# A change to a kernel

A Trainium2 kernel in Tile for eight cores. Each change is traced through the code before it is run; then its result is given, and at the end why.

## The inputs

From the reference program:

~~~python
kernel_name = 'mk_flamingo_gated_d1_seqx_r2_dc914b'
~~~

The reference program's inputs, by name, type and shape, before any split over the cores:

~~~text
x: bfloat16 [4, 2048, 512]
ctx_768: bfloat16 [4, 154, 384]
g_xattn: bfloat16 [1]
g_ffn: bfloat16 [1]
L0_xattn_Wq: bfloat16 [512, 1024]
L0_xattn_Wk: bfloat16 [384, 1024]
L0_xattn_Wv: bfloat16 [384, 1024]
L0_xattn_Wo: bfloat16 [1024, 512]
L0_xattn_bo: bfloat16 [512]
L0_ffn_router_w: bfloat16 [512, 8]
L0_ffn_w1: bfloat16 [8, 512, 2048]
L0_ffn_w2: bfloat16 [8, 2048, 512]
~~~

## The kernel

This version passes the check below. Parts that the changes do not touch are left out, as marked.

~~~python
from contextlib import ExitStack
from concourse import mybir, bass
ALU = mybir.AluOpType
ACT = mybir.ActivationFunctionType
AX = mybir.AxisListType
ENG = mybir.EngineType
BF = mybir.dt.bfloat16
F32 = mybir.dt.float32
I32 = mybir.dt.int32
PSUM = bass.MemoryType.PSUM
NT = 8
D = 512
H = 16
KEYS = 154
REM = KEYS - 128
TE = 4
RW = 516
GROUPS = [list(range(8))]
REACH = 60.0
def input_shard_spec():
    eight = ("core_a", "core_b", "hbm")
    return {
        "x": (("core_a", "core_b"), "hbm", None),
        "ctx_768": (("core_a", "core_b"), None, None),
        "L0_ffn_w1": (eight, None, None),
        "L0_ffn_w2": (eight, None, None),
    }
def kernel(tc, ins, outs):
    with tc.manual_schedule():
        _body(tc, ins, outs)
def _body(tc, ins, outs):
    nc = tc.nc
    x = ins["x"][:].rearrange("b s d -> (b s) d")
    ctx = ins["ctx_768"][:].rearrange("b s d -> (b s) d")
    wq, wk, wv, wo = (ins["L0_xattn_W" + c][:] for c in "qkvo")
    bo = ins["L0_xattn_bo"][:]
    rw = ins["L0_ffn_router_w"][:]
    w1 = ins["L0_ffn_w1"][:].rearrange("e d f -> (e d) f")
    w2 = ins["L0_ffn_w2"][:].rearrange("e f d -> (e f) d")
    out = outs[0][:].rearrange("b s d -> (b s) d")
    ag = nc.dram_tensor("ag_rows", [NT * 8 * 128, RW], BF)
    agt = ag[:].rearrange("(t r p) d -> p r t d", t=NT, r=8)
    es = ExitStack()
    const = es.enter_context(tc.tile_pool(name="const", bufs=1))
    work = es.enter_context(tc.tile_pool(name="work", bufs=2))
    early_cm = tc.tile_pool(name="early", bufs=1)
    early = early_cm.__enter__()
    pick_e = const.tile([128, 8, TE], BF, name="pick_e")
    pick_l = const.tile([128, 8, NT - TE], BF, name="pick_l")
    xt = early.tile([128, NT, D], BF, name="xt")
    ctx_s = early.tile([128, 2, 384], BF, name="ctx_s")
    wk_s = early.tile([128, 3, 1024], BF, name="wk_s")
    wq_s = early.tile([128, 4, 1024], BF, name="wq_s")
    wv_s = early.tile([128, 3, 1024], BF, name="wv_s")
    gx = early.tile([128, 2], BF, name="gx")
    bo_s = early.tile([128, D], BF, name="bo_s")
    rw_s = early.tile([128, 4, 8], BF, name="rw_s")
    wo_s = const.tile([128, 8, D], BF, name="wo_s")
    w1_s = const.tile([128, 4, 2048], BF, name="w1_s")
    w2_s = const.tile([128, 16, D], BF, name="w2_s")
    xv = x.rearrange("(t p) d -> p t d", p=128)
    wqv = wq.rearrange("(k p) n -> p k n", p=128)
    nc.scalar.preload_act_table_set("natural_log_exp_and_others")
    diff = early.tile([128, 128], BF, name="diff")
    nc.gpsimd.iota(diff[:], pattern=[[1, 128]], base=0, channel_multiplier=-1,
                   allow_small_or_imprecise_dtypes=True)
    nc.sync.dma_start(out=ctx_s[:, 0], in_=ctx[0:128])
    nc.scalar.dma_start(out=xt[:, 0:2], in_=xv[:, 0:2])
    nc.sync.dma_start(out=ctx_s[0:REM, 1], in_=ctx[128:KEYS])
    nc.sync.dma_start(out=wk_s[:], in_=wk.rearrange("(k p) n -> p k n", p=128))
    nc.sync.dma_start(out=xt[:, 2:4], in_=xv[:, 2:4])
    nc.sync.dma_start(out=wq_s[:, :, 0:512], in_=wqv[:, :, 0:512])
    nc.sync.dma_start(out=wq_s[:, :, 512:1024], in_=wqv[:, :, 512:1024])
    nc.sync.dma_start(out=xt[:, 4:8], in_=xv[:, 4:8])
    nc.sync.dma_start(out=wv_s[:], in_=wv.rearrange("(k p) n -> p k n", p=128))
    nc.sync.dma_start(out=wo_s[:], in_=wo.rearrange("(k p) n -> p k n", p=128))
    nc.sync.dma_start(out=w1_s[:], in_=w1.rearrange("(k p) f -> p k f", p=128))
    nc.sync.dma_start(out=w2_s[:], in_=w2.rearrange("(k p) d -> p k d", p=128))
    eps = const.tile([128, 1], F32, name="eps")
    nc.gpsimd.memset(eps[:], 1e-5)
    ident = const.tile([128, 128], BF, name="ident")
    nc.vector.tensor_scalar(ident[:], diff[:], 0.0, None, ALU.is_equal)
    kr = const.tile([128, 8, 64], BF, name="kr")
    nc.gpsimd.memset(kr[:], 0.0)
    nc.gpsimd.dma_start(out=gx[:, 0:1], in_=ins["g_xattn"][:].rearrange("(o f) -> o f", o=1).to_broadcast([128, 1]))
    nc.gpsimd.dma_start(out=gx[:, 1:2], in_=ins["g_ffn"][:].rearrange("(o f) -> o f", o=1).to_broadcast([128, 1]))
    nc.gpsimd.dma_start(out=bo_s[:], in_=bo.rearrange("(o d) -> o d", o=1).to_broadcast([128, D]))
    nc.gpsimd.dma_start(out=rw_s[:], in_=rw.rearrange("(k p) e -> p k e", p=128))
    ones = const.tile([128, 128], BF, name="ones")
    nc.gpsimd.memset(ones[:], 1.0)
    vr = const.tile([128, 4, 4, 65], BF, name="vr")
    nc.gpsimd.memset(vr[:], 0.0)
    for j in range(4):
        nc.gpsimd.memset(vr[32 * j:32 * j + REM, :, j, 64:65], 1.0)
    vm = const.tile([128, H, 65], BF, name="vm")
    nc.gpsimd.memset(vm[:, :, 64:65], 1.0)
    halves = early.tile([128, 2], BF, name="halves")
    nc.gpsimd.memset(halves[:], 0.0)
    nc.gpsimd.memset(halves[0:64, 0:1], 1.0)
    nc.gpsimd.memset(halves[64:128, 1:2], 1.0)
    big = early.tile([128, 2], BF, name="big")
    nc.gpsimd.memset(big[:], 0.0)
    nmt = const.tile([128, NT * 128], BF, name="nmt")
    nc.gpsimd.memset(nmt[:], 0.0)
    bo_t = early.tile([128, D], F32, name="bo_t")
    ht = early.tile([128, 4, NT * 128], BF, name="ht")
    xb = const.tile([128, NT, D], F32, name="xb")
    qt = const.tile([128, 8, NT * 128], BF, name="qt")
    kt = const.tile([128, 8, KEYS], BF, name="kt")
    ctxt = early.tile([128, 3, KEYS], BF, name="ctxt")
    x1 = [const.tile([128, D], BF, name=f"x1_{t}") for t in range(NT)]
    auxb = const.tile([128, NT, 4], BF, name="auxb")
    pick = const.tile([128, NT], BF, name="pick")
    mk_e = const.tile([128, 8, NT], BF, name="mk_e")
    nc.gpsimd.memset(mk_e[:], 0.0)
    es1 = ExitStack()
    cc = es1.enter_context(tc.collective(replica_groups=GROUPS, shared_outs=[ag[:], pick_e[:], pick_l[:]], sems=4))
    s_pick, s_row = (cc.sems[0], cc.sems[1]), (cc.sems[2], cc.sems[3])
    def rstd_of(mv, rstd, tag):
        n = mv.shape[1]
        ln = work.tile([128, n, 1], F32, name="ln", tag="ln" + tag)
        nc.scalar.activation(ln[:], mv[:, :, 1:2], ACT.Ln, bias=eps[:])
        nc.scalar.activation(rstd, ln[:], ACT.Exp, scale=-0.5)
    def moments(src, mv, tag):
        st = work.tile([128, 6], F32, name="st", tag="st" + tag, bufs=4)
        nc.vector.bn_stats(st[:], src)
        nc.vector.bn_aggr(mv, st[:])
    psa = ExitStack()
    ps1 = psa.enter_context(tc.tile_pool(name="ps_one", bufs=2, space=PSUM))
    pss = psa.enter_context(tc.tile_pool(name="ps_s", bufs=2, space=PSUM))
    pst = psa.enter_context(tc.tile_pool(name="ps_st", bufs=2, space=PSUM))
    mv1 = early.tile([128, NT, 2], F32, name="mv1")
    rs1 = early.tile([128, NT, 1], F32, name="rs1")
    hbs = {}
    def norm_stats(t0):
        for t in range(t0, t0 + 2):
            moments(xt[:, t], mv1[:, t], "a")
        rstd_of(mv1[:, t0:t0 + 2], rs1[:, t0:t0 + 2], "a")
    def norm_apply(t):
        hb = early.tile([128, D], BF, name="hb", bufs=4)
        nc.vector.tensor_scalar(hb[:], xt[:, t], mv1[:, t, 0:1], rs1[:, t], ALU.subtract, ALU.mult)
        hbs[t] = hb
    def norm_turn(t):
        tp = ps1.tile([128, 4, 128], BF, name="tp", tag="one")
        for k in range(4):
            nc.tensor.transpose(tp[:, k], hbs[t][:, k * 128:(k + 1) * 128], ident[:])
        nc.vector.tensor_copy(ht[:, :, t * 128:(t + 1) * 128], tp[:])
    def queries(ch, m, copy):
        qp = ps1.tile([128, D], F32, name="qp", tag="one")
        for k in range(4):
            nc.tensor.matmul(qp[:], lhsT=wq_s[:, k, m * 128:(m + 1) * 128],
                             rhs=ht[:, k, ch * 512:(ch + 1) * 512], start=(k == 0), stop=(k == 3))
        copy(qt[:, m, ch * 512:(ch + 1) * 512], qp[:])
    def keys(m0, n):
        kp = pst.tile([128, n, KEYS], F32, name="kp", tag="st")
        for m in range(m0, m0 + n):
            for k in range(3):
                nc.tensor.matmul(kp[:, m - m0], lhsT=wk_s[:, k, m * 128:(m + 1) * 128], rhs=ctxt[:, k],
                                 start=(k == 0), stop=(k == 2))
        nc.scalar.copy(kt[:, m0:m0 + n], kp[:])
        nc.gpsimd.tensor_copy(kr[0:64, m0:m0 + n, 0:REM], kt[0:64, m0:m0 + n, 128:KEYS])
        nc.gpsimd.tensor_copy(kr[64:128, m0:m0 + n, 32:32 + REM], kt[64:128, m0:m0 + n, 128:KEYS])
    def vals(c):
        vp = pst.tile([128, 2, D], F32, name="vp", tag="st")
        for k in range(3):
            nc.tensor.matmul(vp[:, 0], lhsT=ctxt[:, k, 0:128], rhs=wv_s[:, k, c * 512:(c + 1) * 512],
                             start=(k == 0), stop=(k == 2))
        for k in range(3):
            for j in range(4):
                nc.tensor.matmul(vp[32 * j:32 * j + REM, 1], lhsT=ctxt[:, k, 128:KEYS],
                                 rhs=wv_s[:, k, c * 512:(c + 1) * 512], start=(k == 0), stop=(k == 2),
                                 tile_position=(0, 32 * j))
        nc.scalar.copy(vm[:, 8 * c:8 * c + 8, 0:64], vp[:, 0].rearrange("p (h d) -> p h d", d=64))
        for j in range(4):
            nc.scalar.copy(
                vr[32 * j:32 * j + REM, 2 * c:2 * c + 2, j, 0:64],
                vp[32 * j:32 * j + REM, 1].rearrange("p (g j d) -> p g j d", g=2, j=4)[:, :, j])
    gram = pss.tile([128, 8, 64], F32, name="gram", tag="sp")
    gs = early.tile([128, 8, 64], BF, name="gs")
    ku = early.tile([128, 8, KEYS], BF, name="ku")
    def gram_of(m):
        for k in range(4):
            for b in range(2):
                w = wq_s[:, k, (2 * m + b) * 64:(2 * m + b + 1) * 64]
                nc.tensor.matmul(gram[64 * b:64 * b + 64, m], lhsT=w, rhs=w, start=(k == 0), stop=(k == 3))
    def gram_keys(m0, n):
        up = pst.tile([128, n, KEYS], F32, name="up", tag="st")
        for m in range(m0, m0 + n):
            for b in range(2):
                r = slice(64 * b, 64 * b + 64)
                nc.tensor.matmul(up[r, m - m0], lhsT=gs[r, m], rhs=kt[r, m], start=True, stop=True)
        nc.vector.tensor_tensor(ku[:, m0:m0 + n], up[:], kt[:, m0:m0 + n], ALU.mult)
    def lengths():
        sq = pst.tile([128, 2, 8, 2], F32, name="sq", tag="st")
        for m in range(8):
            nc.tensor.matmul(sq[:, 0, m], lhsT=ku[:, m, 0:128], rhs=halves[:], start=True, stop=True)
            nc.tensor.matmul(sq[0:REM, 1, m], lhsT=ku[:, m, 128:KEYS], rhs=halves[:], start=True, stop=True)
        nc.vector.tensor_reduce(big[:, 0:1], sq[:, 0].rearrange("p m b -> p (m b)"), AX.X, ALU.max)
        nc.vector.tensor_reduce(big[0:REM, 1:2], sq[0:REM, 1].rearrange("p m b -> p (m b)"), AX.X, ALU.max)
    wide = const.tile([1, 1], I32, name="wide")
    def compare():
        bt = pst.tile([1, 2, 128], BF, name="bt", tag="st")
        for i in range(2):
            nc.tensor.transpose(bt[:, i], big[:, i:i + 1], ident[:])
        top = early.tile([1, 1], F32, name="top")
        nc.vector.tensor_reduce(top[:], bt[:].rearrange("o i p -> o (i p)"), AX.X, ALU.max)
        nc.vector.tensor_single_scalar(wide[:], top[:], (REACH * 8.0) ** 2 / D, op=ALU.is_ge)
    norm_stats(0)
    for k in range(3):
        cp = ps1.tile([128, KEYS], BF, name="cp", tag="one")
        nc.tensor.transpose(cp[:, 0:128], ctx_s[:, 0, k * 128:(k + 1) * 128], ident[:])
        nc.tensor.transpose(cp[:, 128:KEYS], ctx_s[0:REM, 1, k * 128:(k + 1) * 128], ident[0:REM, 0:REM])
        nc.vector.tensor_copy(ctxt[:, k], cp[:])
    norm_apply(0)
    norm_apply(1)
    keys(0, 3)
    norm_turn(0)
    norm_turn(1)
    norm_stats(2)
    keys(3, 3)
    norm_apply(2)
    norm_apply(3)
    keys(6, 2)
    norm_turn(2)
    norm_turn(3)
    queries(0, 0, nc.scalar.copy)
    queries(0, 1, nc.scalar.copy)
    norm_stats(4)
    for m in range(4):
        gram_of(m)
    queries(0, 2, nc.scalar.copy)
    queries(0, 3, nc.scalar.copy)
    norm_apply(4)
    norm_apply(5)
    for m in range(4, 8):
        gram_of(m)
    nc.scalar.copy(gs[:], gram[:])
    queries(0, 4, nc.scalar.copy)
    norm_stats(6)
    queries(0, 5, nc.scalar.copy)
    gram_keys(0, 3)
    norm_turn(4)
    norm_apply(6)
    norm_apply(7)
    gram_keys(3, 3)
    queries(0, 6, nc.scalar.copy)
    gram_keys(6, 2)
    norm_turn(5)
    queries(0, 7, nc.scalar.copy)
    lengths()
    norm_turn(6)
    norm_turn(7)
    vals(0)
    compare()
    flag = nc.values_load(wide[:], engines=[ENG.PE, ENG.DVE], min_val=0, max_val=1)
    vals(1)
    slot_f = const.tile([128, 768], F32, name="slot_f")
    slot_b = const.tile([64, 256], BF, name="slot_b")
    slotp = const.tile([128, NT], F32, name="slotp")
    erev = const.tile([128, 4, 8], F32, name="erev")
# ... lines 261 to 268 left out
    ci = const.tile([128, 4], I32, name="ci")
    nc.gpsimd.iota(ci[:, 0:1], pattern=[[0, 1]], base=0, channel_multiplier=1)
    sel_m = const.tile([128, 8, 128], BF, name="sel_m")
    nc.gpsimd.tensor_scalar(
        sel_m[0:64], ident[0:64, 0:16:2].unsqueeze(2).to_broadcast([64, 8, 128]), -1.0, None, ALU.mult)
    nc.gpsimd.tensor_scalar(
        sel_m[64:128], ident[64:128, 65:80:2].unsqueeze(2).to_broadcast([64, 8, 128]), -1.0, None, ALU.mult)
    sel_r = const.tile([128, 8, 2, 32], BF, name="sel_r")
    nc.gpsimd.memset(sel_r[:], 0.0)
    nc.gpsimd.tensor_scalar(
        sel_r[0:64, :, :, 0:REM],
        ident[0:64, 0:16].rearrange("p (a b) -> p a b", b=2).unsqueeze(3).to_broadcast([64, 8, 2, REM]),
        -1.0, None, ALU.mult)
    nm = const.tile([128, 128], BF, name="nm")
    def row_max(t):
        tsl = slice(t * 128, (t + 1) * 128)
        nc.vector.memset(nm[:], 0.0)
        for h0, n in ((0, 6), (6, 6), (12, 4)):
            sp = pst.tile([128, 2, 512], F32, name="sp", tag="st")
            for i in range(n):
                h = h0 + i
                b, j = i % 2, i // 2
                r = 64 * (h % 2)
                nc.tensor.matmul(sp[:, b, j * KEYS:(j + 1) * KEYS], lhsT=qt[r:r + 64, h // 2, tsl],
                                 rhs=kt[r:r + 64, h // 2], start=True, stop=True)
            nc.vector.tensor_reduce(
                nm[:, h0:h0 + n].rearrange("p (j b) -> p b j", b=2),
                sp[:, :, 0:(n // 2) * KEYS].rearrange("p b (j s) -> p b j s", s=KEYS),
                AX.X, ALU.max)
        nc.vector.tensor_copy(nm[:, 64:80], nm[:, 0:16])
        np_ = ps1.tile([128, 128], BF, name="np_", tag="one")
        nc.tensor.transpose(np_[:], nm[:], ident[:])
        nc.vector.tensor_copy(nmt[:, tsl], np_[:])
    def guard(ch):
        with tc.If(flag > 0):
            for t in range(4 * ch, 4 * ch + 4):
                row_max(t)
    pt = [[None] * 8, [None] * 8]
    pr = [[None] * 2, [None] * 2]
    pools = {}
    def probs(ch, j):
        csl = slice(ch * 512, (ch + 1) * 512)
        sp = pst.tile([128, 2, 512], F32, name="stp", tag="st")
        for b in range(2):
            r = 64 * b
            nc.tensor.matmul(sp[:, b], lhsT=kt[r:r + 64, j, 0:128], rhs=qt[r:r + 64, j, csl],
                             start=True, stop=False)
        for b in range(2):
# ... lines 317 to 319 left out
        p = pools["att"].tile([128, 2, 512], BF, name="pt", bufs=16)
        nc.scalar.activation(p[:], sp[:], ACT.Exp, scale=0.125)
        pt[ch][j] = p
    def probs_rem(ch, gg):
        csl = slice(ch * 512, (ch + 1) * 512)
        sp = pst.tile([128, 2, 512], F32, name="srp", tag="st")
        for i in range(2):
            for b in range(2):
                pair = 2 * (2 * gg + i) + b
                nc.tensor.matmul(sp[64 * b:64 * b + 64, i], lhsT=kr[:, pair], rhs=qt[:, pair, csl],
                                 start=True, stop=False)
            for b in range(2):
# ... lines 332 to 334 left out
        p = pools["att"].tile([128, 2, 512], BF, name="pr", bufs=4)
        nc.scalar.activation(p[:], sp[:], ACT.Exp, scale=0.125)
        pr[ch][gg] = p
    o_sb, ots, x1ts, sts = {}, {}, {}, {}
    def values(t, pool, tag, g0, n):
        ch = t // 4
        lsl = slice((t % 4) * 128, (t % 4 + 1) * 128)
        if g0 == 0:
            o_sb[t] = pools["att"].tile([128, H, 64], BF, name="o_s", bufs=2)
        av = pool.tile([128, n, 512], F32, name="av", tag=tag)
        for i in range(n):
            g = g0 + i
            nc.tensor.matmul(av[:, i, 0:260], lhsT=pr[ch][g // 2][:, g % 2, lsl],
                             rhs=vr[:, g].rearrange("p j d -> p (j d)"), start=True, stop=False,
                             skip_group_check=True)
# ... lines 350 to 354 left out
        rec = work.tile([128, n, 4, 1], F32, name="rec")
# ... lines 356 to 359 left out
    def turn(t, op_):
        for m in range(8):
            nc.tensor.transpose(op_[:, m], o_sb[t][:, 2 * m:2 * m + 2].rearrange("p h d -> p (h d)"), ident[:])
        ot = pools["att"].tile([128, 8, 128], BF, name="ot", bufs=2)
        nc.scalar.copy(ot[:], op_[:])
        ots[t] = ot
    def project(t, hook=lambda m: None):
        wp = ps1.tile([128, D], F32, name="wp", tag="one")
        for m in range(8):
            nc.tensor.matmul(wp[:], lhsT=ots[t][:, m], rhs=wo_s[:, m], start=(m == 0), stop=(m == 7))
            hook(m)
        nc.vector.scalar_tensor_tensor(x1[t][:], wp[:], tg[:, 0:1], xb[:, t], ALU.mult, ALU.add)
    row_inc = [0, 0]
    def send_row(t):
        row_inc[t >= TE] += cc.remote_dma_broadcast_einops(
            agt[:, :, t, 0:D], x1[t][:], remote_sem=s_row[t >= TE], repeat="R p f -> S p R f")
    def spread(t):
        moments(x1[t][:], mv2[:, t], "b")
    def scale(t):
        rstd_of(mv2[:, t:t + 1], aux[:, t:t + 1, 2:3], "b")
    mv2 = const.tile([128, NT, 2], F32, name="mv2")
    aux = const.tile([128, NT, 4], F32, name="aux")
    lg = const.tile([128, NT, 8], F32, name="lg")
    nc.gpsimd.memset(auxb[:], 0.0)
    def turn_x1(t, xp):
        for k in range(4):
            nc.tensor.transpose(xp[:, k], x1[t][:, k * 128:(k + 1) * 128], ident[:])
        x1t = pools["att"].tile([128, 4, 128], BF, name="x1t", bufs=2)
        nc.scalar.copy(x1t[:], xp[:])
        x1ts[t] = x1t
    def route(t):
        lp = ps1.tile([128, 8], F32, name="lp", tag="one")
        for q in range(8):
            nc.tensor.matmul(lp[:], lhsT=x1ts[t][:, q % 4], rhs=rwh[:, q // 4, q % 4],
                             start=(q == 0), stop=(q == 7))
        nc.vector.tensor_scalar(lg[:, t], lp[:], aux[:, t, 2:3], None, ALU.mult)
    def choose(t0, n, pick_in, sem):
        ts = slice(t0, t0 + n)
        lm = work.tile([128, n, 1], F32, name="lm")
        nc.vector.tensor_reduce(lm[:], lg[:, ts], AX.X, ALU.max)
        ld = work.tile([128, n, 8], F32, name="ld")
        nc.vector.tensor_tensor(ld[:], lg[:, ts], lm[:].to_broadcast([128, n, 8]), ALU.subtract)
        eq = work.tile([128, n, 8], F32, name="eq")
        nc.vector.scalar_tensor_tensor(eq[:], ld[:], 0.0, erev[:, 0:n], ALU.is_ge, ALU.mult)
        nc.vector.tensor_reduce(pick[:, ts].unsqueeze(2), eq[:], AX.X, ALU.max)
        ex = work.tile([128, n, 8], F32, name="ex")
        nc.scalar.activation(ex[:], ld[:], ACT.Exp)
        inc = cc.remote_dma_broadcast_einops(
            pick_in[:], pick[:, ts], remote_sem=sem, repeat="R p f -> S p R f")
        sm = work.tile([128, n, 1], F32, name="sm")
        nc.vector.tensor_reduce(sm[:], ex[:], AX.X, ALU.add)
        nc.vector.reciprocal(sm[:], sm[:])
        nc.vector.tensor_copy(auxb[:, ts, 1:2], mv2[:, ts, 0:1])
        nc.vector.tensor_copy(auxb[:, ts, 2:3], aux[:, ts, 2:3])
        nc.vector.tensor_scalar(auxb[:, ts, 0:1], sm[:], tg[:, 1:2], None, ALU.mult)
        return inc
    def send_aux(t0, n):
        row_inc[t0 >= TE] += cc.remote_dma_broadcast_einops(
            agt[:, :, t0:t0 + n, D:RW], auxb[:, t0:t0 + n], remote_sem=s_row[t0 >= TE],
            repeat="R p t f -> S p R t f")
    guard(0)
    tg = const.tile([128, 2], F32, name="tg")
    att_cm = tc.tile_pool(name="att", bufs=2, side="right")
    pools["att"] = att_cm.__enter__()
    def small_consts():
# ... lines 425 to 434 left out
        rm = pss.tile([128, 8], F32, name="rm", tag="sp")
        for k in range(4):
            nc.tensor.matmul(rm[:], lhsT=ones[:], rhs=rw_s[:, k], start=(k == 0), stop=(k == 3))
        rmean = work.tile([128, 8], F32, name="rmean", bufs=1)
        nc.vector.tensor_scalar(rmean[:], rm[:], 1.0 / D, None, ALU.mult)
        rwc = work.tile([128, 4, 8], F32, name="rwc", bufs=1)
# ... lines 441 to 453 left out
        cf = const.tile([128, 4], F32, name="cf")
# ... lines 455 to 458 left out
    rwh = const.tile([128, 2, 4, 8], BF, name="rwh")
    uinc = const.tile([128, 128], BF, name="uinc")
    uexc = const.tile([128, 128], BF, name="uexc")
    sup = const.tile([128, 128], BF, name="sup")
    step = const.tile([128, 128], BF, name="step")
    wcol = const.tile([128, 2], BF, name="wcol")
# ... lines 465 to 473 left out
    mine = const.tile([128, 1], F32, name="mine")
    nc.vector.tensor_copy(mine[:], erev[:, 0, bass.ds(pid, 1)])
    is_mine = const.tile([128, 8], F32, name="is_mine")
    nc.vector.tensor_scalar(is_mine[:], erev[:, 0], mine[:], None, ALU.is_equal)
    is_prior = const.tile([128, 8], F32, name="is_prior")
# ... lines 479 to 482 left out
    def one(name, shape, dtype):
        return ps1.tile(shape, dtype, name=name, tag="one")
    def side(name, shape, dtype):
        return pss.tile(shape, dtype, name=name, tag="sp")
    dw = pss.tile([128, 2], F32, name="dw", tag="sp")
# ... lines 488 to 490 left out
    late = es.enter_context(tc.tile_pool(name="late", bufs=2, reuse_waits="tile"))
    def find(mk, cols, tag, n, order, compare_slots, places, got):
        tot = side("tot", [cols, 1], F32)
        nc.tensor.matmul(tot[:], lhsT=mk, rhs=ones[:, 0:1], start=True, stop=True)
        tots = late.tile([cols, 1], BF, name="tots" + tag, bufs=1)
        nc.vector.tensor_copy(tots[:], tot[:])
        dmk = late.tile([128, cols], BF, name="dmk" + tag, bufs=1)
# ... lines 498 to 506 left out
        col = late.tile([cols, 1], F32, name="col" + tag, bufs=1)
        nc.vector.tensor_copy(col[:], cps[:, 0:1])
        wsb = late.tile([cols, 131], BF, name="wsb" + tag, bufs=1)
        nc.vector.tensor_copy(wsb[:, 128:129], cps[:, 1:2])
        nc.vector.tensor_copy(wsb[:, 129:131], wcol[0:cols])
        past = late.tile([cols, n * 128], BF, name="past" + tag, bufs=1)
        compare_slots(past, col)
        nc.vector.tensor_copy(wsb[:, 0:128], wps[:])
        cnt = late.tile([128, n], F32, name="cnt" + tag, bufs=1)
        idx = late.tile([128, 2, n], F32, name="idx" + tag, bufs=1)
        got["idx"] = idx
        for a in order:
# ... lines 519 to 523 left out
            sl = late.tile([128, 2, 1], F32, name="sl", bufs=2)
            nc.vector.tensor_tensor(sl[:], places[:, a:a + 2].unsqueeze(2), gps[:, :, 128:129], ALU.subtract)
            for u in range(2):
                junk = late.tile([128, 128], BF, name="junk")
# ... lines 528 to 533 left out
            got[a] = True
    def fetch(rows, idx, n):
        nc.gpsimd.indirect_dma_start(
            out=rows, out_offset=None, in_=ag[0:n], in_offset=bass.IndirectOffsetOnAxis(ap=idx, axis=0))
    def place(rows, idx):
        ins_ = nc.gpsimd.indirect_dma_start(
            out=out, out_offset=bass.IndirectOffsetOnAxis(ap=idx, axis=0), in_=rows, in_offset=None)
        tc.declare_no_dep(ins_.ins, group="scatter", reason="tokens are distinct")
        tc.add_to_no_dep_group("scatter", ins_.ins)
    xg = [late.tile([128, RW], BF, name=f"xg{a}", bufs=1) for a in range(NT)]
    res = [late.tile([128, RW], BF, name=f"res{a}", bufs=1) for a in range(2)]
    early_find = {}
    early_rows = late.tile([128, 2], I32, name="early_rows", bufs=1)
    def find_early():
        nc.vector.tensor_scalar(mk_e[:, :, 0:TE], pick_e[:], mine[:], None, ALU.is_equal)
        yield
        def compare_slots(past, col):
            nc.vector.tensor_scalar(past[:], slot_b[:], col[:], None, ALU.is_ge)
        yield from find(mk_e[:].rearrange("p r t -> p (r t)"), 64, "a", 2, (0,), compare_slots, slotp, early_find)
        nc.vector.tensor_single_scalar(early_rows[:], early_find["idx"][:, 0], TE * 1024.0 - 1.0, op=ALU.min)
    for t in range(4):
# ... lines 555 to 562 left out
        if t >= 1:
            project(t - 1)
            send_row(t - 1)
        turn(t, one("op_", [128, 8, 128], BF))
        if t >= 2:
            turn_x1(t - 2, one("xp", [128, 4, 128], BF))
            spread(t - 2)
            scale(t - 2)
    probs_rem(1, 0)
    project(3)
# ... lines 573 to 577 left out
    def find_some(m):
        if m in (2, 5):
            next(finding)
    for t in range(4, NT):
        values(t, pst, "st", 0, 2)
        turn_x1(t - 2, side("xp", [128, 4, 128], BF))
        scale(t - 2)
        if t == 6:
            cc.wait_inc(s_pick[0], p_inc, acquire=[pick_e[:]])
            next(finding)
        values(t, pst, "st", 2, 2)
        route(t - 2)
        if t == 5:
            p_inc = choose(0, TE, pick_e, s_pick[0])
            send_aux(0, TE)
        if t > 4:
            project(t - 1, find_some if t == 6 else lambda m: None)
        if t == 5:
            send_row(4)
        turn(t, side("op_", [128, 8, 128], BF))
        spread(t - 1)
        if t == 6:
            for _ in finding:
                pass
            cc.wait_inc(s_row[0], row_inc[0], acquire=[ag[0:TE * 1024]])
            for a in range(2):
                fetch(xg[a][:], early_rows[:, a:a + 1], TE * 1024)
    send_row(5)
    turn_x1(6, side("xp", [128, 4, 128], BF))
    scale(6)
    prepared = {}
    def prepare(a, src, tag=""):
        aux = late.tile([128, 4], F32, name="auxg" + tag, bufs=3)
        nc.vector.tensor_copy(aux[:], src[:, D:RW])
        hb = late.tile([128, D], BF, name="hb2" + tag)
        nc.vector.tensor_scalar(hb[:], src[:, 0:D], aux[:, 1:2], aux[:, 2:3], ALU.subtract, ALU.mult)
        prepared[a] = (aux, hb)
    def turn_h(a, copy=nc.vector.tensor_copy, tag=""):
        aux, hb = prepared[a]
        tp = side("tp2", [128, 4, 128], BF)
        for k in range(4):
            nc.tensor.transpose(tp[:, k], hb[:, k * 128:(k + 1) * 128], ident[:])
        h2 = late.tile([128, 4, 128], BF, name="h2" + tag)
        copy(h2[:], tp[:])
        prepared[a] = (aux, h2)
    yps = {}
    def up(a, hook, gl=None):
        _, h2 = prepared[a]
        if gl is None:
            gl = late.tile([128, 16, 128], BF, name="gl")
        for f8 in range(2):
            hp = pst.tile([128, 8, 128], F32, name="hp", tag="st")
            for f in range(8):
                for k in range(4):
                    nc.tensor.matmul(hp[:, f], lhsT=w1_s[:, k, (8 * f8 + f) * 128:(8 * f8 + f + 1) * 128],
                                     rhs=h2[:, k], start=(k == 0), stop=(k == 3))
                hook(8 * f8 + f)
            nc.scalar.activation(gl[:, 8 * f8:8 * f8 + 8], hp[:], ACT.Gelu_apprx_tanh)
        return gl
    def down(gl, yp, hook):
        for f in range(16):
            nc.tensor.matmul(yp[:], lhsT=gl[:, f], rhs=w2_s[:, f], start=(f == 0), stop=(f == 15))
            hook(16 + f)
    def idle(i):
        pass
    late_cc = {}
    def last_tokens(i):
        if i == 2:
            turn_x1(7, side("xp", [128, 4, 128], BF))
            scale(7)
        if i == 5:
            route(7)
            late_cc["pick"] = choose(TE, NT - TE, pick_l, s_pick[1])
            nc.scalar.preload_act_table_set("gelu_apprx_tanh_and_others")
            send_row(6)
            send_row(7)
            send_aux(TE, NT - TE)
        if i == 6:
            next(filling)
        if i == 9:
            next(filling)
        if i == 11:
            prepare(1, xg[1])
            turn_h(1)
    c0 = late.tile([128, 1], F32, name="c0", bufs=1)
    chosen = late.tile([128, 64], BF, name="chosen", bufs=1)
    kept = late.tile([128, NT], F32, name="kept", bufs=1)
    wrong = late.tile([1, 1], I32, name="wrong", bufs=1)
    mk = late.tile([128, 128], BF, name="mk", bufs=1)
    i_inc = []
    def fill():
        tots_e = early_find["tots"]
        mke = mk_e[:].rearrange("p r t -> p (r t)")
        cp0 = side("cp0", [128, 1], F32)
        nc.tensor.matmul(cp0[:], lhsT=ones[0:64], rhs=tots_e[:], start=True, stop=True)
        nc.vector.tensor_single_scalar(c0[:], cp0[:], 256.0, op=ALU.min)
        bef_e = late.tile([64, 64], BF, name="bef_e", bufs=1)
        nc.vector.tensor_tensor(bef_e[:], uexc[0:64, 0:64], tots_e[:].to_broadcast([64, 64]), ALU.mult)
        ohx4 = late.tile([128, 8, NT, 8], BF, name="ohx", bufs=1)
        ev = erev[:, 0].unsqueeze(1).unsqueeze(1)
        nc.vector.tensor_tensor(ohx4[:, :, 0:TE], pick_e[:].unsqueeze(3).to_broadcast([128, 8, TE, 8]),
                                ev.to_broadcast([128, 8, TE, 8]), ALU.is_equal)
        yield
        rank_e = side("rank_e", [128, 64], F32)
        nc.tensor.matmul(rank_e[:], lhsT=uinc[:], rhs=mke, start=True, stop=False)
        nc.tensor.matmul(rank_e[:], lhsT=ones[0:64], rhs=bef_e[:], start=False, stop=True)
        nc.vector.scalar_tensor_tensor(chosen[:], rank_e[:], 256.5, mke, ALU.is_le, ALU.mult)
        yield
        nc.vector.tensor_tensor(ohx4[:, :, TE:NT], pick_l[:].unsqueeze(3).to_broadcast([128, 8, NT - TE, 8]),
                                ev.to_broadcast([128, 8, NT - TE, 8]), ALU.is_equal)
        ohx = ohx4[:].rearrange("p r t e -> p (r t) e")
        yield
        tot = side("tot", [64, 8], F32)
        for e in range(8):
            nc.tensor.matmul(tot[:, e:e + 1], lhsT=ohx[:, :, e], rhs=ones[:, 0:1], start=True, stop=True)
        tots = late.tile([64, 8], BF, name="tots", bufs=1)
        nc.vector.tensor_copy(tots[:], tot[:])
        before = late.tile([64, 64, 8], BF, name="before", bufs=1)
        nc.vector.tensor_tensor(before[:], uexc[0:64, 0:64].unsqueeze(2).to_broadcast([64, 64, 8]),
                                tots[:].unsqueeze(1).to_broadcast([64, 64, 8]), ALU.mult)
        yield
        num = side("num", [128, 8], F32)
        nc.tensor.matmul(num[:], lhsT=ones[0:64], rhs=tots[:], start=True, stop=True)
        pos = side("pos", [128, 512], F32)
        nc.tensor.matmul(pos[:], lhsT=uinc[:], rhs=ohx.rearrange("p c e -> p (c e)"), start=True, stop=False)
        nc.tensor.matmul(pos[:], lhsT=ones[0:64], rhs=before[:].rearrange("p c e -> p (c e)"),
                         start=False, stop=True)
        free = late.tile([128, 8], F32, name="free", bufs=1)
        nc.vector.tensor_scalar(free[:], num[:], -1.0, 1024.0, ALU.mult, ALU.add)
        own4 = late.tile([128, 8, NT], BF, name="own", bufs=1)
        nc.vector.tensor_scalar(own4[:, :, TE:NT], pick_l[:], mine[:], None, ALU.is_equal)
        nc.vector.tensor_copy(own4[:, :, 0:TE], mk_e[:, :, 0:TE])
        own = own4[:].rearrange("p r t -> p (r t)")
        over = late.tile([128, 64, 8], BF, name="over", bufs=1)
        nc.vector.scalar_tensor_tensor(over[:], pos[:].rearrange("p (c e) -> p c e", e=8), 1024.5, ohx,
                                       ALU.is_ge, ALU.mult)
        junk9 = late.tile([128, 8], F32, name="junk9")
        first = late.tile([128, 1], F32, name="first", bufs=1)
        nc.vector.scalar_tensor_tensor(junk9[:], free[:], 0.0, is_prior[:], ALU.max, ALU.mult, accum_out=first[:])
        last = late.tile([128, 1], F32, name="last", bufs=1)
        junk7 = late.tile([128, 8], F32, name="junk7")
        nc.vector.scalar_tensor_tensor(junk7[:], free[:], 0.0, is_mine[:], ALU.max, ALU.mult, accum_out=last[:])
        dm = late.tile([128, 64], BF, name="dm", bufs=1)
        nc.vector.tensor_reduce(dm[:], over[:], AX.X, ALU.max)
        n_mine = late.tile([128, 1], F32, name="n_mine", bufs=1)
        nc.vector.tensor_scalar(n_mine[:], last[:], -1.0, 1024.0, ALU.mult, ALU.add)
        nc.vector.tensor_tensor(last[:], last[:], first[:], ALU.add)
        junk6 = late.tile([128, 64], BF, name="junk6")
        kc = late.tile([128, 1], BF, name="kc", bufs=1)
        nc.vector.scalar_tensor_tensor(junk6[:], dm[:], 0.5, chosen[:], ALU.is_lt, ALU.mult, accum_out=kc[:])
        yield
        dt = side("dt", [128, 2], F32)
        nc.tensor.matmul(dt[0:64, 0:1], lhsT=dm[:], rhs=ones[:, 0:1], start=True, stop=True)
        nc.tensor.matmul(dt[:, 1:2], lhsT=ones[:], rhs=kc[:], start=True, stop=True)
        dts = late.tile([64, 1], F32, name="dts", bufs=1)
        nc.vector.scalar_tensor_tensor(own, dm[:], 0.5, own, ALU.is_lt, ALU.mult)
        nc.vector.tensor_copy(dts[:], dt[0:64, 0:1])
        bad = late.tile([128, 1], F32, name="bad", bufs=1)
        nc.vector.tensor_scalar(bad[:], dt[:, 1:2], n_mine[:], -768.5, ALU.subtract, ALU.is_lt)
        db = late.tile([64, 64], BF, name="db", bufs=1)
        nc.vector.tensor_scalar(db[:], uexc[0:64, 0:64], dts[:], None, ALU.mult)
        nok = late.tile([128, 1], F32, name="nok", bufs=1)
        nc.vector.tensor_single_scalar(nok[:], bad[:], 1.0, op=ALU.subtract)
        yield
        rank = side("rank", [128, 64], F32)
        nc.tensor.matmul(rank[:], lhsT=uinc[:], rhs=dm[:], start=True, stop=False)
        nc.tensor.matmul(rank[:], lhsT=ones[0:64], rhs=db[:], start=False, stop=True)
        nc.vector.scalar_tensor_tensor(mk[:, 0:64], chosen[:], nok[:], own, ALU.mult, ALU.add)
        c0n = late.tile([128, 1], F32, name="c0n", bufs=1)
        nc.vector.tensor_tensor(c0n[:], c0[:], nok[:], ALU.mult)
        after = late.tile([128, 64], BF, name="after", bufs=1)
        nc.vector.scalar_tensor_tensor(after[:], rank[:], first[:], dm[:], ALU.is_gt, ALU.mult)
        nc.vector.tensor_copy(wrong[:], bad[0:1])
        nc.vector.scalar_tensor_tensor(mk[:, 64:128], rank[:], last[:], after[:], ALU.is_le, ALU.mult)
        places = late.tile([128, NT], F32, name="places", bufs=1)
        sel = late.tile([128, 1, 2], F32, name="sel", bufs=1)
        def compare_slots(past, col):
            nc.vector.tensor_scalar(past[:, 256:1024], slot_f[:], col[:], None, ALU.is_ge)
            col2 = late.tile([128, 1], F32, name="col2", bufs=1)
            nc.vector.tensor_scalar(col2[:], col[:], c0n[:], 768.0, ALU.subtract, ALU.subtract)
            nc.vector.tensor_copy(places[:, 2:NT], slotp[:, 0:6])
            nc.vector.tensor_scalar(past[:, 0:256], slot_f[:, 0:256], col2[:], None, ALU.is_ge)
# ... lines 760 to 762 left out
        rows = late.tile([128, NT], I32, name="rows", bufs=1)
        next(finder)
        yield
        next(finder)
        nc.vector.tensor_scalar(places[:, 0:2], slotp[:, 0:2], c0n[:], 768.0, ALU.add, ALU.add)
        nc.vector.tensor_scalar(sel[:, 0], slotp[:, 0:2], c0n[:], 0.0, ALU.add, ALU.is_lt)
        yield
        next(finder)
        idx = full["idx"]
        nc.vector.tensor_copy(rows[:, 2:4], idx[:, 0, 2:4])
        fetch(xg[2][:], rows[:, 2:3], 8192)
        yield
        next(finder)
        de = late.tile([128, 2, 2], F32, name="de", bufs=1)
        nc.vector.tensor_tensor(de[:], early_find["idx"][:], idx[:, :, 0:2], ALU.subtract)
        nc.vector.tensor_tensor(de[:], de[:], sel[:].to_broadcast([128, 2, 2]), ALU.mult)
        nc.vector.tensor_tensor(idx[:, :, 0:2], idx[:, :, 0:2], de[:], ALU.add)
        nc.vector.tensor_copy(rows[:, 0:2], idx[:, 0, 0:2])
        fetch(res[0][:], rows[:, 0:1], 8192)
        fetch(res[1][:], rows[:, 1:2], 8192)
        fetch(xg[3][:], rows[:, 3:4], 8192)
        yield
        next(finder)
        nc.vector.tensor_scalar(kept[:, 0:2], slotp[:, 0:2], 768.0, n_mine[:], ALU.add, ALU.is_lt)
        nc.vector.tensor_tensor(kept[:, 0:2], kept[:, 0:2], sel[:, 0], ALU.max)
        yield
        next(finder, None)
        tidx = late.tile([128, NT], I32, name="tidx", bufs=1)
        nc.vector.tensor_copy(tidx[:], idx[:, 1])
        i_inc.append(cc.remote_dma_broadcast_einops(
            ridx[:], tidx[:], remote_sem=s_idx, repeat="R p f -> S p R f"))
        nc.vector.tensor_copy(rows[:, 4:NT], idx[:, 0, 4:NT])
        nc.vector.tensor_tensor(n_mine[:], n_mine[:], c0n[:], ALU.add)
        nc.vector.tensor_scalar(kept[:, 2:NT], slotp[:, 0:6], n_mine[:], None, ALU.is_lt)
        for a in range(4, NT):
            fetch(xg[a][:], rows[:, a:a + 1], 8192)
    filling = fill()
    prepare(0, xg[0])
    project(7)
    route(6)
    turn_h(0, nc.scalar.copy)
    spread(7)
    gl = up(0, last_tokens)
    cc.wait_inc(s_pick[1], late_cc["pick"], acquire=[pick_l[:]])
    cc.wait_inc(s_row[1], row_inc[1], acquire=[ag[TE * 1024:]])
    es1.close()
    att_cm.__exit__(None, None, None)
    far = es.enter_context(tc.tile_pool(name="far", bufs=1, side="right", reuse_waits="tile"))
    ridx = far.tile([128, 8, NT], I32, name="ridx")
    yall = [far.tile([128, 8, D], BF, name=f"yall{a}") for a in range(NT)]
    cc = es.enter_context(tc.collective(
        replica_groups=GROUPS, shared_outs=[ridx[:]] + [t[:] for t in yall], sems=9))
    s_idx, s_y = cc.sems[0], cc.sems[1:9]
    y_inc = {}
    def send(a):
        aux, _ = prepared[a]
        if a < 2:
            aux = late.tile([128, 1], F32, name="auxr")
            nc.vector.tensor_copy(aux[:], res[a][:, D:D + 1])
        nc.vector.tensor_tensor(aux[:, 0:1], aux[:, 0:1], kept[:, a:a + 1], ALU.mult)
        yo = late.tile([128, D], BF, name="yo", bufs=3)
        nc.vector.scalar_tensor_tensor(yo[:], yps[a][:], aux[:, 0:1], (res[a] if a < 2 else xg[a])[:, 0:D],
                                       ALU.mult, ALU.add)
        y_inc[a] = cc.remote_dma_broadcast_einops(
            yall[a][:], yo[:], remote_sem=s_y[a], repeat="R p f -> S p R f")
    def scatter(a, r0, r1):
        if r0 == 0:
            cc.wait_inc(s_y[a], y_inc[a], acquire=[yall[a][:]])
        for r in range(r0, r1):
            place(yall[a][:, r], ridx[:, r, a:a + 1])
    def filler(i):
        if (i < 16 and i % 3 == 2) or (i >= 16 and i % 3 == 1):
            next(filling, None)
    yps[0] = one("yp", [128, D], F32)
    down(gl, yps[0], filler)
    gl = up(1, filler)
    for _ in filling:
        pass
    redo = nc.values_load(wrong[:], engines=[ENG.PE, ENG.Activation, ENG.DVE], min_val=0, max_val=1)
    with tc.If(redo > 0):
        for a in range(2):
            prepare(a, res[a], "r")
            turn_h(a, tag="r")
            up(a, idle, gl)
            if a == 0:
                down(gl, yps[0], idle)
    yps[1] = one("yp", [128, D], F32)
    down(gl, yps[1], idle)
    prepare(2, xg[2])
    turn_h(2)
    send(0)
    send(1)
    cc.wait_inc(s_idx, i_inc[0], acquire=[ridx[:]])
    scatter(0, 0, 8)
    for a in range(2, NT):
        def ahead(i):
            if i == 10 and a + 1 < NT:
                prepare(a + 1, xg[a + 1])
                turn_h(a + 1)
        gl = up(a, ahead)
        yps[a] = one("yp", [128, D], F32)
        down(gl, yps[a], idle)
        if a > 2:
            scatter(a - 2, 4, 8)
        send(a)
        scatter(a - 1, 0, 4)
    scatter(NT - 2, 4, 8)
# ... lines 870 to 873 left out
~~~

## The check

Each version is built for the chip and then run in the instruction-level simulator with its race detector on. The run must end, and the outputs must be finite and agree with the reference within bounds. A version can fail by a data race, a semaphore race, a deadlock, NaN or inf, wrong values, a read of memory that it has not written, or a refusal by the build. The simulator fills memory that was never written with NaN and refuses most reads of bytes that still belong to an earlier tile. Tile gives a tile its slot at its first write; tiles of one tag take their slots in the order in which the code first writes them, while other ready work may be reordered; a deadlock over slots is found when the kernel is built.

## Change 1, to the kernel above

~~~diff
--- before.py
+++ after.py
@@ -64,13 +64,13 @@
     diff = early.tile([128, 128], BF, name="diff")
     nc.gpsimd.iota(diff[:], pattern=[[1, 128]], base=0, channel_multiplier=-1,
                    allow_small_or_imprecise_dtypes=True)
-    nc.sync.dma_start(out=ctx_s[:, 0], in_=ctx[0:128])
-    nc.scalar.dma_start(out=xt[:, 0:2], in_=xv[:, 0:2])
-    nc.sync.dma_start(out=ctx_s[0:REM, 1], in_=ctx[128:KEYS])
-    nc.sync.dma_start(out=wk_s[:], in_=wk.rearrange("(k p) n -> p k n", p=128))
+    nc.scalar.dma_start(out=ctx_s[:, 0], in_=ctx[0:128])
+    nc.scalar.dma_start(out=ctx_s[0:REM, 1], in_=ctx[128:KEYS])
+    nc.sync.dma_start(out=xt[:, 0:2], in_=xv[:, 0:2])
     nc.sync.dma_start(out=xt[:, 2:4], in_=xv[:, 2:4])
     nc.sync.dma_start(out=wq_s[:, :, 0:512], in_=wqv[:, :, 0:512])
     nc.sync.dma_start(out=wq_s[:, :, 512:1024], in_=wqv[:, :, 512:1024])
+    nc.sync.dma_start(out=wk_s[:], in_=wk.rearrange("(k p) n -> p k n", p=128))
     nc.sync.dma_start(out=xt[:, 4:8], in_=xv[:, 4:8])
     nc.sync.dma_start(out=wv_s[:], in_=wv.rearrange("(k p) n -> p k n", p=128))
     nc.sync.dma_start(out=wo_s[:], in_=wo.rearrange("(k p) n -> p k n", p=128))
@@ -82,10 +82,6 @@
     nc.vector.tensor_scalar(ident[:], diff[:], 0.0, None, ALU.is_equal)
     kr = const.tile([128, 8, 64], BF, name="kr")
     nc.gpsimd.memset(kr[:], 0.0)
-    nc.gpsimd.dma_start(out=gx[:, 0:1], in_=ins["g_xattn"][:].rearrange("(o f) -> o f", o=1).to_broadcast([128, 1]))
-    nc.gpsimd.dma_start(out=gx[:, 1:2], in_=ins["g_ffn"][:].rearrange("(o f) -> o f", o=1).to_broadcast([128, 1]))
-    nc.gpsimd.dma_start(out=bo_s[:], in_=bo.rearrange("(o d) -> o d", o=1).to_broadcast([128, D]))
-    nc.gpsimd.dma_start(out=rw_s[:], in_=rw.rearrange("(k p) e -> p k e", p=128))
     ones = const.tile([128, 128], BF, name="ones")
     nc.gpsimd.memset(ones[:], 1.0)
     vr = const.tile([128, 4, 4, 65], BF, name="vr")
@@ -102,6 +98,10 @@
     nc.gpsimd.memset(big[:], 0.0)
     nmt = const.tile([128, NT * 128], BF, name="nmt")
     nc.gpsimd.memset(nmt[:], 0.0)
+    nc.gpsimd.dma_start(out=gx[:, 0:1], in_=ins["g_xattn"][:].rearrange("(o f) -> o f", o=1).to_broadcast([128, 1]))
+    nc.gpsimd.dma_start(out=gx[:, 1:2], in_=ins["g_ffn"][:].rearrange("(o f) -> o f", o=1).to_broadcast([128, 1]))
+    nc.gpsimd.dma_start(out=bo_s[:], in_=bo.rearrange("(o d) -> o d", o=1).to_broadcast([128, D]))
+    nc.gpsimd.dma_start(out=rw_s[:], in_=rw.rearrange("(k p) e -> p k e", p=128))
     bo_t = early.tile([128, D], F32, name="bo_t")
     ht = early.tile([128, 4, NT * 128], BF, name="ht")
     xb = const.tile([128, NT, D], F32, name="xb")
@@ -132,25 +132,26 @@
     mv1 = early.tile([128, NT, 2], F32, name="mv1")
     rs1 = early.tile([128, NT, 1], F32, name="rs1")
     hbs = {}
-    def norm_stats(t0):
-        for t in range(t0, t0 + 2):
+    def norm_stats(t0, n=2):
+        for t in range(t0, t0 + n):
             moments(xt[:, t], mv1[:, t], "a")
-        rstd_of(mv1[:, t0:t0 + 2], rs1[:, t0:t0 + 2], "a")
+        rstd_of(mv1[:, t0:t0 + n], rs1[:, t0:t0 + n], "a")
     def norm_apply(t):
         hb = early.tile([128, D], BF, name="hb", bufs=4)
         nc.vector.tensor_scalar(hb[:], xt[:, t], mv1[:, t, 0:1], rs1[:, t], ALU.subtract, ALU.mult)
         hbs[t] = hb
-    def norm_turn(t):
+    def norm_turn(t, copy=nc.vector.tensor_copy):
         tp = ps1.tile([128, 4, 128], BF, name="tp", tag="one")
         for k in range(4):
             nc.tensor.transpose(tp[:, k], hbs[t][:, k * 128:(k + 1) * 128], ident[:])
-        nc.vector.tensor_copy(ht[:, :, t * 128:(t + 1) * 128], tp[:])
-    def queries(ch, m, copy):
-        qp = ps1.tile([128, D], F32, name="qp", tag="one")
+        copy(ht[:, :, t * 128:(t + 1) * 128], tp[:])
+    def queries(ch, m, copy, c0=0, n=512):
+        qp = ps1.tile([128, n], F32, name="qp", tag="one")
+        cols = slice(ch * 512 + c0, ch * 512 + c0 + n)
         for k in range(4):
             nc.tensor.matmul(qp[:], lhsT=wq_s[:, k, m * 128:(m + 1) * 128],
-                             rhs=ht[:, k, ch * 512:(ch + 1) * 512], start=(k == 0), stop=(k == 3))
-        copy(qt[:, m, ch * 512:(ch + 1) * 512], qp[:])
+                             rhs=ht[:, k, cols], start=(k == 0), stop=(k == 3))
+        copy(qt[:, m, cols], qp[:])
     def keys(m0, n):
         kp = pst.tile([128, n, KEYS], F32, name="kp", tag="st")
         for m in range(m0, m0 + n):
@@ -205,48 +206,53 @@
         top = early.tile([1, 1], F32, name="top")
         nc.vector.tensor_reduce(top[:], bt[:].rearrange("o i p -> o (i p)"), AX.X, ALU.max)
         nc.vector.tensor_single_scalar(wide[:], top[:], (REACH * 8.0) ** 2 / D, op=ALU.is_ge)
-    norm_stats(0)
+    warm = pst.tile([128, 2, 512], F32, name="warm", tag="st")
+    for i in range(36):
+        nc.tensor.matmul(warm[:, i % 2, 0:128], lhsT=ident[:], rhs=ident[:], start=True, stop=True)
+    norm_stats(0, 1)
+    norm_stats(1, 1)
+    norm_apply(0)
+    norm_stats(2, 1)
+    norm_apply(1)
     for k in range(3):
         cp = ps1.tile([128, KEYS], BF, name="cp", tag="one")
         nc.tensor.transpose(cp[:, 0:128], ctx_s[:, 0, k * 128:(k + 1) * 128], ident[:])
         nc.tensor.transpose(cp[:, 128:KEYS], ctx_s[0:REM, 1, k * 128:(k + 1) * 128], ident[0:REM, 0:REM])
-        nc.vector.tensor_copy(ctxt[:, k], cp[:])
-    norm_apply(0)
-    norm_apply(1)
-    keys(0, 3)
-    norm_turn(0)
-    norm_turn(1)
-    norm_stats(2)
-    keys(3, 3)
+        nc.scalar.copy(ctxt[:, k], cp[:])
+    norm_turn(0, nc.scalar.copy)
+    norm_stats(3, 1)
     norm_apply(2)
+    norm_turn(1, nc.scalar.copy)
     norm_apply(3)
-    keys(6, 2)
-    norm_turn(2)
-    norm_turn(3)
-    queries(0, 0, nc.scalar.copy)
-    queries(0, 1, nc.scalar.copy)
-    norm_stats(4)
+    for m in range(4):
+        queries(0, m, nc.vector.tensor_copy if m % 2 else nc.scalar.copy, 0, 256)
+    norm_turn(2, nc.scalar.copy)
+    norm_turn(3, nc.scalar.copy)
+    for m in range(4):
+        queries(0, m, nc.vector.tensor_copy if m % 2 else nc.scalar.copy, 256, 256)
     for m in range(4):
         gram_of(m)
-    queries(0, 2, nc.scalar.copy)
-    queries(0, 3, nc.scalar.copy)
-    norm_apply(4)
-    norm_apply(5)
+    queries(0, 4, nc.scalar.copy)
+    queries(0, 5, nc.vector.tensor_copy)
+    keys(0, 3)
     for m in range(4, 8):
         gram_of(m)
     nc.scalar.copy(gs[:], gram[:])
-    queries(0, 4, nc.scalar.copy)
+    keys(3, 3)
+    norm_stats(4)
+    keys(6, 2)
+    queries(0, 6, nc.scalar.copy)
+    norm_apply(4)
+    norm_apply(5)
+    gram_keys(0, 3)
+    queries(0, 7, nc.scalar.copy)
     norm_stats(6)
-    queries(0, 5, nc.scalar.copy)
-    gram_keys(0, 3)
+    gram_keys(3, 3)
     norm_turn(4)
     norm_apply(6)
     norm_apply(7)
-    gram_keys(3, 3)
-    queries(0, 6, nc.scalar.copy)
     gram_keys(6, 2)
     norm_turn(5)
-    queries(0, 7, nc.scalar.copy)
     lengths()
     norm_turn(6)
     norm_turn(7)
@@ -643,22 +649,16 @@
     late_cc = {}
     def last_tokens(i):
         if i == 2:
-            turn_x1(7, side("xp", [128, 4, 128], BF))
-            scale(7)
-        if i == 5:
             route(7)
             late_cc["pick"] = choose(TE, NT - TE, pick_l, s_pick[1])
             nc.scalar.preload_act_table_set("gelu_apprx_tanh_and_others")
             send_row(6)
             send_row(7)
             send_aux(TE, NT - TE)
-        if i == 6:
+        if i == 11:
+            cc.wait_inc(s_pick[1], late_cc["pick"], acquire=[pick_l[:]])
+        if i in (4, 7, 11, 14):
             next(filling)
-        if i == 9:
-            next(filling)
-        if i == 11:
-            prepare(1, xg[1])
-            turn_h(1)
     c0 = late.tile([128, 1], F32, name="c0", bufs=1)
     chosen = late.tile([128, 64], BF, name="chosen", bufs=1)
     kept = late.tile([128, NT], F32, name="kept", bufs=1)
@@ -794,16 +794,17 @@
         nc.vector.tensor_copy(rows[:, 4:NT], idx[:, 0, 4:NT])
         nc.vector.tensor_tensor(n_mine[:], n_mine[:], c0n[:], ALU.add)
         nc.vector.tensor_scalar(kept[:, 2:NT], slotp[:, 0:6], n_mine[:], None, ALU.is_lt)
-        for a in range(4, NT):
-            fetch(xg[a][:], rows[:, a:a + 1], 8192)
+        got_rows.append(rows)
+    got_rows = []
     filling = fill()
     prepare(0, xg[0])
     project(7)
     route(6)
     turn_h(0, nc.scalar.copy)
+    turn_x1(7, side("xp", [128, 4, 128], BF))
     spread(7)
+    scale(7)
     gl = up(0, last_tokens)
-    cc.wait_inc(s_pick[1], late_cc["pick"], acquire=[pick_l[:]])
     cc.wait_inc(s_row[1], row_inc[1], acquire=[ag[TE * 1024:]])
     es1.close()
     att_cm.__exit__(None, None, None)
@@ -831,6 +832,9 @@
         for r in range(r0, r1):
             place(yall[a][:, r], ridx[:, r, a:a + 1])
     def filler(i):
+        if i == 24 and 1 not in prepared:
+            prepare(1, xg[1])
+            turn_h(1)
         if (i < 16 and i % 3 == 2) or (i >= 16 and i % 3 == 1):
             next(filling, None)
     yps[0] = one("yp", [128, D], F32)
@@ -848,10 +852,13 @@
                 down(gl, yps[0], idle)
     yps[1] = one("yp", [128, D], F32)
     down(gl, yps[1], idle)
+    send(0)
     prepare(2, xg[2])
     turn_h(2)
-    send(0)
     send(1)
+    rows = got_rows[0]
+    for a in range(4, NT):
+        fetch(xg[a][:], rows[:, a:a + 1], 8192)
     cc.wait_inc(s_idx, i_inc[0], acquire=[ridx[:]])
     scatter(0, 0, 8)
     for a in range(2, NT):
~~~

### Trace

1. The diff in order, without judgement.
   - Loads: `ctx_s` moves to the scalar queue, `xt[:, 0:2]` to sync, and `wk_s` behind `wq_s`.
   - The four gpsimd loads of `gx`, `bo_s` and `rw_s` move behind the memsets.
   - `norm_stats` gains `n`, `norm_turn` gains `copy`, and `queries` gains `c0, n`.
   - A `warm` tile is added (tag "st", 36 matmuls), and the opening phase is reordered.
   - `last_tokens`: `route(7)`, `choose` and the sends move to i=2. The `s_pick[1]` wait moves to i=11. `next(filling)` runs at 4, 7, 11 and 14. `turn_x1(7)` and `scale(7)` go before `up(0)`.
   - `prepare(1)` and `turn_h(1)` move to `filler(24)`.
   - The fetches of `xg[4..7]` move behind `send(1)` through `got_rows`, and `send(0)` moves before `prepare(2)`.

2. Loads. Does any reader precede its load in the code? The transposes read `ctx_s[:, 0]` and `ctx_s[0:REM, 1]`, the same two regions the scalar queue fills. `keys(0, 3)` reads `wk_s` long after its `dma_start`. The printed reader of `rw_s` is in `small_consts`, after the moved loads; readers of `gx` and `bo_s` are not printed. These are tracked tile accesses, so the semaphores follow the new queues. The shapes are unchanged.

3. `warm`. [128, 2, 512] F32 is 4 KiB, two banks. With "st" at 2 buffers of 2 banks, "one" 2 banks and "sp" 2 banks, the total stays 8. Trip 0 writes bank half 0, columns 0:128; trip 1 half 1; trip 35 half 1. `ident` is written earlier by VectorE. Nothing reads `warm`, so no unwritten byte is exposed. The first `kp` takes the other slot. The second `kp` takes `warm`'s slot, and its matmuls follow on the same PE. The Trainium skill's tensor-engine page says matmuls start and complete in program order, and each `kp` group has its own `start=True`.

4. Normalisation. Calls are stats 0, stats 1, apply 0, stats 2, apply 1, turn 0, stats 3, apply 2, turn 1, apply 3. Each apply finds `mv1[:, t]` and `rs1[:, t]` written. `mv1[:, 0:1]` has `mv.shape[1]` = 1, so `ln` is [128, 1, 1]; later calls make [128, 2, 1] under the same tag, and a tag takes the largest size. `hb` has 4 buffers: apply(4) needs hb0, whose last reader is turn(0); apply(7) needs hb3, read by turn(3). Both readers come first in the code. No slot cycle forms here.

5. Queries. For m=0..3, columns 0:256 come after turns 0 and 1, and columns 256:512 after turns 2 and 3. For m=4..7 all 512 columns follow turn 3. Together all eight m of `qt[:, m, 0:512]` are written. `qp` of 256 F32 is 1 KiB, inside one bank. VectorE and ScalarE may both read PSUM and write bf16 to SBUF. `nc.scalar.copy(ctxt[:, k], cp[:])` is legal too.

6. Gram chain. `gram_of(0..7)` writes the "sp" tile, and `gs` is copied after all eight. keys(0,3), (3,3), (6,2) each precede the matching `gram_keys`. `lengths()` follows the last of them. While `gram` groups are interrupted by queries and keys, those go to other banks; inside `gram` each k=0..3 group finishes before the next opens, so a later `start` clears only bits of finished sums.

7. Tail of attention. `turn_x1(7)` needs `x1[7]` from `project(7)`, printed before it. The x1t slot is that of token 5, whose `route(5)` ran at t=7. `spread(7)` writes `mv2[:, 7]` before `scale(7)`. At i=2 `route(7)` takes an "one" slot; no `yp` exists yet. `choose` uses Exp before the gelu preload, and the first Gelu follows i=7. The table order is kept.

8. The pick wait. Does anything read `pick_l` before arrival? `next(filling)` at 4 runs cp0 and the early `ohx4`; at 7 `rank_e`; at 11 the `wait_inc` is printed above the `next`, which runs `ohx4[:, :, TE:NT]`, the first read of `pick_l`. `late_cc["pick"]` was set at i=2. Every core sends its pick at i=2 ahead of the wait, so no core waits for a peer that is itself held before sending. The one removed wait is replaced, and the `s_row[1]` wait still stands before `es1.close()`.

9. Generator counts. Segment 4 (tot, before) ends at i=14. In `down(0)` the filler fires at 16, 19, 22, 25, 28, 31: segments 5 to 10. In `fill`, `ridx` and `s_idx` are touched only in segment 13, at i=8 of `up(1)`, after `far` and the new `cc` exist. Segment 5 uses both "sp" slots, for `num` and `pos`, and both are read within it.

10. `turn_h(1)` at i=24. The condition is true once, in `down(0)`; `up` reaches only 15. `prepared[1]` therefore exists before `up(1)`, and `xg[1]` was fetched at t=6. The "sp" tile `tp2` now falls between two steps of `fill`, at 22 and 25. Could `find` hold both "sp" slots across that yield, with the releasing copies behind the `h2` copy on VectorE? That would be a cycle. The printed start of `find` reads `tot` into `tots` at once. The allocation of `cps` and `wps`, and the yield, lie in lines that are left out (`find` and part of `fill`), so the point is undecided. In the early find, the side tile `op_` falls after the second next, with no cycle in the passing version.

11. Sends. `send(0)` reads `yps[0]`, `res[0]` and `kept[:, 0:1]`, all complete after the filling loop and the `tc.If(redo > 0)` block, which may rewrite `yps[0]`. It releases the "one" slot that `yps[2]` needs. `auxg` has 3 buffers, and tokens 0, 1, 2 use one each.

12. Late fetches. `rows[:, 4:NT]` is written in the final segment, and `got_rows.append(rows)` follows it; `for _ in filling` drains it before `got_rows[0]`. `rows` has its own single-buffer tag. `xg[4]` is first read by `prepare(4)` at a=3, i=10, after its fetch; `xg[7]` at a=6. `ag` was acquired before `es1.close()`. Indirect loads stay on gpsimd, where the Trainium skill's DMA page puts them.

13. Weighing. No printed line shows a missing writer, a removed wait left unreplaced, or an illegal operand. The riskiest new access is the read of `pick_l` inside `up(0)`, closed by `cc.wait_inc(s_pick[1], ...)` above the `next` at i=11. The residual risk is a slot cycle over "sp" at i=24, which would appear as a deadlock at build. The forecast is a pass.

Verdict before the run: it passes the check (chance of passing: 76 in 100).

### Result

The version passed the check.

## Why change 1 passed

A near version failed with a data race:

~~~text
concourse.bass_interp.WorkerRaceCondition: Worker process crashed during simulation: 1 (exit code 1), 2 (exit code 1), 3 (exit code 1), 5 (exit code 1), 6 (exit code 1), 7 (exit code 1), 8 (exit code 1)
Worker 1 raised bass_rust.RaceCondition: Multi-core race on pick_l_106: prior op issued by core 0, current op issued by core 0 (detected on core 0)
READ(pick_l_106) without proper synchronization with prior op WRITE(pick_l_106) that updates collective_1_88 to 2, but this READ only waited on collective_1_88 >= 0.
[cut]
~~~

From that version to this one:

~~~diff
--- before.py
+++ after.py
@@ -656,4 +656,6 @@
             send_row(7)
             send_aux(TE, NT - TE)
+        if i == 11:
+            cc.wait_inc(s_pick[1], late_cc["pick"], acquire=[pick_l[:]])
         if i in (4, 7, 11, 14):
             next(filling)
@@ -804,5 +806,4 @@
     scale(7)
     gl = up(0, last_tokens)
-    cc.wait_inc(s_pick[1], late_cc["pick"], acquire=[pick_l[:]])
     cc.wait_inc(s_row[1], row_inc[1], acquire=[ag[TE * 1024:]])
     es1.close()
~~~

The easiest place to break is the first read of `pick_l`. The change runs `next(filling)` at i = 4, 7, 11 and 14 of `up(0)`, and the third segment of `fill` reads `pick_l[:]` into `ohx4[:, :, TE:NT]`. Before the change only two segments ran inside `up(0)`, so the wait after it came ahead of that read.

This version puts `cc.wait_inc(s_pick[1], late_cc["pick"], acquire=[pick_l[:]])` above the `next` at i = 11. This rule decides the case: by default the call executes nothing and holds no engine; of the reads and writes of the acquired buffer, only later ones wait for the count. It must therefore be traced before the reader.

The near version kept the wait below `gl = up(0, last_tokens)`. Its message shows a READ of `pick_l` that waited only for >= 0, against a write that raises the semaphore to 2. The message names no reading line, but the `ohx4` comparison is the only read of `pick_l` in the four segments run inside `up(0)`. The later `own4` read is in segment 5, after the old wait. The count is available too: `choose` stores it at i = 2.

On a chip. No chip run of this version is shown, and a pass in the simulator leaves that open.

The trace in hindsight. The forecast was right, and step 8 decided it by the real cause: it placed the first `pick_l` read in the segment at i = 11, under the wait.

Step 6 is false in "each k=0..3 group finishes before the next opens". In `gram_of` the loop over b is inside k, so the b = 0 and b = 1 groups are open together for all four k. They write partitions 0 to 63 and 64 to 127, which are different quadrants, and the Trainium skill's PSUM page makes the cleared region per bank and quadrant, so neither clears the other.

Step 10 rested on left-out lines of `find`; the pass settles that `turn_h(1)` at i = 24 makes no slot cycle in the build.

To carry over. When a generator that reads a buffer written by peers is advanced earlier, count its yields to the first read and check that the `cc.wait_inc` acquiring that buffer is traced before that step.
